# A change to a kernel

A Trainium2 kernel in raw Bass. Each change is traced through the code before it is run; then its result is given, and at the end why.

## The inputs

From the reference program:

~~~python
kernel_name = 'mk_macaron_d1_jaxref_r8_05fe4f'
~~~

The reference program's inputs, by name, type and shape:

~~~text
L0_attn_x: float32 [8, 512, 128]
L0_attn_Wq: float32 [128, 128]
L0_attn_Wk: float32 [128, 64]
L0_attn_Wv: float32 [128, 64]
L0_attn_Wo: float32 [128, 128]
L0_attn_head_scales: float32 [8]
L0_attn_head_dirs: float32 [8, 3]
L0_ffn_gate_w: float32 [16, 128]
L0_ffn_w1: float32 [16, 128, 512]
L0_ffn_w2: float32 [16, 512, 128]
~~~

## The kernel

This version passes the check below. Parts that the changes do not touch are left out, as marked.

~~~python
from contextlib import ExitStack
import numpy as np
import concourse.bass as bass
from concourse import mybir
F32 = mybir.dt.float32
BF16 = mybir.dt.bfloat16
I32 = mybir.dt.int32
ALU = mybir.AluOpType
ACT = mybir.ActivationFunctionType
X = mybir.AxisListType.X
P = 128
B, T, D = 8, 512, 128
TOKENS = B * T
TILES = TOKENS // P
TB = T // P
H, KV, HD = 8, 4, 16
G = H // KV
SINKS = 4
E, FF = 16, 512
# ... lines 20 to 23 left out
FC = FF // P
# ... lines 25 to 33 left out
SG = 32
SR = G * SG
PAYS = 4
def constants():
# ... lines 38 to 40 left out
    def add(name, a):
        a = np.ascontiguousarray(a, np.float32).reshape(P, -1)
        tabs[name] = a
        cols[name] = a.shape[1]
# ... lines 45 to 54 left out
    row = np.arange(P)[:, None]
    sink_of = np.where(np.arange(SR) % SG < KV * SINKS, np.arange(SR) % SINKS, -1)
    own_kv = (row % SG // SINKS) == np.arange(KV)[None, :]
# ... lines 58 to 84 left out
        self.sem, self.base, self.local, self.turn = sem, 0, 0, None
    def enter(self, turn, per):
        self.base, self.local, self.turn, self.per = self.value(), 0, turn, per
    def leave(self, turns):
        assert self.local == self.per, (self.sem, self.local, self.per)
        self.base, self.local, self.turn = self.base + turns * self.per, 0, None
# ... lines 91 to 96 left out
class Bank:
    def __init__(self):
        self.last = None
    def take(self, eng, i, sem, reads, wait=lambda eng, s, value: eng.wait_ge(s, value)):
        if self.last is not None:
            s, value, at = self.last
            v = value(at if isinstance(at, int) == isinstance(i, int) else i - 1)
            if not isinstance(v, int) or v > 0:
                wait(eng, s, v)
        self.last = (sem, reads, i)
# ... lines 107 to 109 left out
def macaron(nc, x, Wq, Wk, Wv, Wo, head_scales, head_dirs, gate_w, w1, w2, out):
# ... lines 111 to 124 left out
    with ctx:
        def sb(name, shape, dt=F32):
            return ctx.enter_context(nc.sbuf_tensor(name, shape, dt))
        def sem(name):
            return ctx.enter_context(nc.semaphore(name))
        cft = sb("cft", [P, cf.shape[1]])
        cht = sb("cht", [P, ch.shape[1]], BF16)
        tab = {k: cft[:, a:b] for k, (a, b) in at.items()}
        tab16 = {k: cht[:, a:b] for k, (a, b) in ath.items()}
        ident, identb = tab["ident"], tab16["identb"]
# ... lines 135 to 139 left out
        wo = sb("wo", [P, D])
# ... lines 141 to 150 left out
        veps_b = sb("veps", [P, B, TB])
        rstd_b = sb("rstd", [P, B, TB])
        mv, veps, rstd = ([a[:, b] for b in range(B)] for a in (mv_b, veps_b, rstd_b))
        nbias = sb("nbias", [P, TB])
        xn = sb("xn", [P, TB, D])
# ... lines 156 to 179 left out
        astats = sb("astats", [P, TB, 6])
        amv = sb("amv", [P, TB, 2])
        aveps = sb("aveps", [P, TB])
        arstd = sb("arstd", [P, TB])
        anbias = sb("anbias", [P, TB])
        an = sb("an", [P, TB, D])
        anT = sb("anT", [P, TB, P])
        qkv = sb("qkv", [P, TB, H + KV, HD])
        vall = sb("vall", [P, TILES, KV, HD])
        vaug = sb("vaug", [P, TB, KV, 2 * HD])
# ... lines 190 to 194 left out
        qkT = sb("qkT", [P, TB, G + 1, P])
        qmT = [sb(f"qmT{i}", [P, G, P]) for i in range(2)]
        kd = [sb(f"kd{i}", [P, KV, SINKS]) for i in range(2)]
        mx = sb("mx", [P, H])
        junk = sb("junk", [P, H, 2 * P], BF16)
        nsink = sb("nsink", [P, H])
# ... lines 201 to 207 stand in the diff
        on = sb("on", [P, D])
        oT = sb("oT", [P, P])
        sc = [ctx.enter_context(nc.psum_tensor(f"sc{i}", [P, 2, 512], F32)) for i in range(2)]
        b4, b5, b6, b7 = (ctx.enter_context(nc.psum_tensor(f"b{i}", [P, 512], F32)) for i in (4, 5, 6, 7))
        hid = [sc[0][:, 0, 0:CAP], sc[0][:, 1, 0:CAP], sc[1][:, 0, 0:CAP], sc[1][:, 1, 0:CAP]]
        yps = [b6[:, 0:CAP], b7[:, 0:CAP]]
# ... lines 214 to 219 left out
        x1_in = sem("x1_in")
# ... lines 221 to 229 left out
        r_var = sem("r_var")
        r_rstd = sem("r_rstd")
        r_shift = sem("r_shift")
        r_xn = sem("r_xn")
# ... lines 234 to 254 left out
        a_var = sem("a_var")
        a_rstd = sem("a_rstd")
        a_shift = sem("a_shift")
        a_xn = sem("a_xn")
        a_turned = sem("a_turned")
        a_xnT = sem("a_xnT")
        a_qkv = sem("a_qkv")
        a_qkv_copied = sem("a_qkv_copied")
        a_roped = sem("a_roped")
# ... lines 264 to 267 left out
        a_vs = sem("a_vs")
        a_vsink = sem("a_vsink")
        qk_turned = sem("qk_turned")
        qk_copied = sem("qk_copied")
        v_copied = sem("v_copied")
        s_ready = sem("s_ready")
        s_maxed = sem("s_maxed")
        sink_ready = sem("sink_ready")
        nm_ready = sem("nm_ready")
        nm_turned = sem("nm_turned")
        nm_copied = sem("nm_copied")
        sinks_cleared = sem("sinks_cleared")
        ps_diff = sem("ps_diff")
        ps_exp = sem("ps_exp")
        ps_turned = sem("ps_turned")
        ps_copied = sem("ps_copied")
        st_ready = sem("st_ready")
        st_exp = sem("st_exp")
        pv_ready = sem("pv_ready")
        u_copied = sem("u_copied")
        u_turned = sem("u_turned")
        o_normed = sem("o_normed")
        o_turned = sem("o_turned")
        o_copied = sem("o_copied")
        wo_ready = sem("wo_ready")
        x_added = sem("x_added")
        N_WEIGHTS = 8
        ST = TB - 1
        def wait(eng, s, value):
            if not isinstance(value, int) or value > 0:
                eng.wait_ge(s, value)
# ... lines 299 to 304 left out
        def has(i, n):
            return not isinstance(i, int) or 0 <= i < n
# ... lines 307 to 331 left out
        HALVES = (range(0, TB // 2), range(TB // 2, TB))
        LAST = 2 * B - 1
        def scattered_of(b):
            return scattered[b % PAYS], 16 * TB * ((B + b) // PAYS)
        def tiles(n, k):
            return xall[:, bass.ds(n, k), :]
        def rotate(v, link, bb, u, done):
            half, h = HD // 2, H + KV
# ... lines 340 to 420 left out
        def _(pe):
            mm, turn = nc.tensor.matmul, nc.tensor.transpose
            bank4, bank5, bank6, bank7 = Bank(), Bank(), Bank(), Bank()
            def warm(n, into=sc[1][:, 1, :]):
                for _ in range(n):
                    mm(into, identb, cht[:, 0:512], start=True, stop=True)
# ... lines 427 to 429 left out
            def r_turn(g, i, g_of, bank, ps, normed, ts=range(TB)):
                bank.take(pe, i, r_xnT, lambda i: g_of(i) + 1)
                for t in ts:
                    pe.wait_ge(r_xn, normed + (t + 1))
                    last = turn(ps[:, P * t:P * (t + 1)], xn[:, t, :], ident)
                last.then_inc(r_turned, 1)
            def r_logit(g, i, g_of, bank, ps, ts=range(TB)):
                pe.wait_ge(r_xnT, g + 1)
                bank.take(pe, i, r_diff, lambda i: g_of(i) + 1)
                for t in ts:
                    last = mm(ps[:, E * t:E * (t + 1)], xnT[:, t, :], gwT[:, :], start=(t == ts[0]), stop=(t == ts[-1]), skip_group_check=True)
                last.then_inc(r_logits, 1)
            def r_ranks(g, i, g_of, bank, ps, ts=range(TB)):
                n = len(ts)
                pe.wait_ge(r_onehot, g + 1)
                bank.take(pe, i, r_based, lambda i: g_of(i) + 1)
                mm(ps[:, 0:n * E], tab16["upto"], onehot[:, ts[0]:ts[0] + n].rearrange("p t e -> p (t e)"), start=True, stop=False, skip_group_check=True)
                for t in range(n):
                    last = mm(ps[:, E * (t + 1):E * (n + 1)].rearrange("p (t e) -> p t e", e=E), tab16["ones"],
                              onehot[:, ts[0] + t:ts[0] + t + 1, :].to_broadcast([P, n - t, E]), start=False, stop=(t == n - 1), skip_group_check=True)
                last.then_inc(r_rank, 1)
# ... lines 451 to 459 left out
            def experts(phase):
                g0 = PAIRS * phase
                def turn_in(p):
                    g = p + g0
                    wait(pe, e_rows, (max(g - 2, g0) if isinstance(p, int) else g - 2) * PC)
                    for c in range(PC):
                        pe.wait_ge(e_xn, g * PC + (c + 1))
                        last = turn(b4[:, P * c:P * (c + 1)] if c < 4 else b5[:, 0:P], en[:, c, :], ident)
# ... lines 468 to 477 left out
                def down(p, a):
# ... lines 479 to 481 left out
                    for f in range(FC):
                        pe.wait_ge(e_gelu, (g * 2 + a) * FC + f + 1)
                        last = mm(yps[a], w2s[a][:, f, :], hT[a][:, f, :], start=(f == 0), stop=(f == FC - 1))
                    last.then_inc(e_yps[a], 1)
                def turn_back(p):
# ... lines 487 to 493 left out
                    for c in range(PC):
                        last = turn(b4[:, P * c:P * (c + 1)] if c < 4 else b5[:, 0:P], yT[:, c, :], ident)
# ... lines 496 to 513 left out
                pe.wait_ge(scattered[PAYS - 1], 16 * TB * (B // PAYS) * (1 + phase))
                warm(8)
                sweep(pe, step, -1, E_LO, E_HI, PAIRS + 1)
            bank4.drain(pe, 0)
            bank5.drain(pe, 0)
            bank6.drain(pe, 0)
            bank7.drain(pe, 0)
            experts(0)
            pe.wait_ge(e_gelu, 2 * PAIRS * FC)
            pe.wait_ge(e_rows, PAIRS * PC)
            for a in range(2):
                pe.wait_ge(e_yT[a], PAIRS)
            pe.wait_ge(weights_in, 16 * N_WEIGHTS)
            pe.wait_ge(weights_scaled, 1)
# ... lines 528 to 548 stand in the diff
            def masks(n, t, h, more):
                if more:
                    pe.wait_ge(s_maxed, (n + 1) * 2 + h + 1)
                lo = 0 if t else 1
                for jj in range(2):
                    bank = sc[h][:, jj, :].rearrange("p (b g q) -> p b g q", b=2, g=G)
                    mm(bank[:, lo:], identb, tab16["turned_window"].rearrange("p (b q) -> p b q", b=2)[:, lo:].unsqueeze(2).to_broadcast([P, 2 - lo, G, P]),
                       start=True, stop=False, skip_group_check=True)
# ... lines 557 to 562 stand in the diff
                bank = sc[j // 2][:, j % 2, :].rearrange("p (g k) -> p g k", g=G)
                return mm(bank[:, g, lo:2 * P], qkT[at, t, g, :], qkT[at, t - 1:t + 1, G, :] if t else qkT[at, t, G, :],
                          start=(g == 0), stop=(g == G - 1), skip_group_check=True)
            def turned_score(n, t, j, kb):
                at = slice(PITCH * j, PITCH * j + KR)
                bank = sc[j // 2][:, j % 2, :].rearrange("p (b g q) -> p b g q", b=2, g=G)
                return mm(bank[:, kb], qkT[at, t - 1 + kb, G, :], qmT[n % 2][at, :, :], start=False, stop=(kb == 1), skip_group_check=True)
            def cross(n, t, h, m, u):
                if has(n, TILES):
                    scores_wait(n, h)
                if has(m, TILES):
                    pe.wait_ge(nm_copied, m + 1)
# ... lines 575 to 584 left out
            def sink_scores(t, b):
                b0 = b
                bank7.take(pe, b, ps_diff, lambda b: b * ST + t)
                cols = b7[:, 0:H * SINKS].rearrange("p (h s) -> p h s", s=SINKS)
                if t == 1:
                    mm(cols, identb, tab16["sink1"].unsqueeze(1).to_broadcast([P, H, SINKS]), start=True, stop=False, skip_group_check=True)
                pe.wait_ge(a_sinks, b0 + 1)
# ... lines 592 to 607 stand in the diff
                mm(b7[0:SR, 0:P], tab["repeat"][0:SINKS, :],
                   vaug[0:SINKS, 0].rearrange("p j c -> p (j c)"), start=True, stop=True).then_inc(a_vs, 1)
# ... lines 610 to 615 stand in the diff
                    for j in range(KV):
                        last = mm(b5[2 * HD * j:2 * HD * (j + 1), 0:G * P], vaug[:, t - 1 + kb, j, :],
                                  probs[t % 2][:, j, kb].rearrange("p g q -> p (g q)"),
                                  start=(kb == first), stop=(t == 0 and kb == 1), skip_group_check=True)
                if not t:
                    last.then_inc(pv_ready, 1)
# ... lines 622 to 707 stand in the diff
                warm(2, b5[:, :])
                r_logit(late[1], B, lambda i: late[1], bank_l, logits, HALVES[1])
                r_ranks(late[1], B, lambda i: late[1], bank_r, ranks, HALVES[1])
            for b in range(-3, B):
                step(b)
            closing()
            pe.wait_ge(st_exp, 2 * TILES)
            pe.wait_ge(u_copied, TILES)
            bank4.drain(pe, 0)
            bank6.drain(pe, 0)
            bank7.drain(pe, 0)
            experts(1)
        @block.scalar
        def _(act):
            act.wait_ge(gw_turned, 1)
            nc.scalar.copy(gwT[:, :], b6[:, 0:E]).then_inc(gw_copied, 1)
            def normalise(n0, dst, r, nb, done, which=range(TB)):
                for t in which:
                    nc.scalar.activation(dst[:, t, :], tiles(n0 + t, 1).rearrange("p a d -> p (a d)"), ACT.Identity,
                                         scale=r[:, t:t + 1], bias=nb[:, t:t + 1]).then_inc(done, 1)
# ... lines 728 to 730 left out
            def r_copy(g, ps=b4, ts=range(TB)):
                act.wait_ge(r_turned, g + 1)
                wait(act, r_logits, min(g, LAST))
                nc.scalar.copy(xnT[:, ts[0]:ts[-1] + 1].rearrange("p t c -> p (t c)"), ps[:, P * ts[0]:P * (ts[-1] + 1)]).then_inc(r_xnT, 1)
            def r_exps(g, ts=range(TB)):
                act.wait_ge(r_diff, g + 1)
                some = slice(ts[0], ts[-1] + 1)
                nc.scalar.activation(lexp[:, some].rearrange("p t e -> p (t e)"), ldiff[:, some].rearrange("p t e -> p (t e)"), ACT.Exp).then_inc(r_exp, 1)
            def r_pay(b, ts=range(TB)):
                act.wait_ge(*scattered_of(b))
                nc.scalar.copy(pay[b % PAYS][:, ts[0]:ts[-1] + 1, 0:D], tiles(b * TB + ts[0], len(ts))).then_inc(r_payx, 1)
# ... lines 742 to 779 left out
            def a_norm_wait(bb):
                wait_apart(act, a_turned, bb)
                wait_apart(act, a_shift, bb + 1)
            def qkv_copy(bb, half):
                act.wait_ge(a_qkv, bb * 2 + half + 1)
                wait(act, a_roped, bb * 2 - 1)
                if bb == 1 and not half:
                    act.wait_ge(a_first, 1)
                ps = b6[:, :].rearrange("p (u h d) -> p u h d", u=2, d=HD)
                nc.scalar.copy(qkv[:, 2 * half:2 * half + 2], ps[:, :, 0:H + KV])
                nc.scalar.copy(vall[:, bass.ds(bb * TB + 2 * half, 2)].rearrange("p u k d -> p u (k d)"),
                               b6[:, :].rearrange("p (u c) -> p u c", u=2)[:, :, D + KV * HD:]).then_inc(a_qkv_copied, 1)
            def sums_copy(f):
                act.wait_ge(pv_ready, f + 1)
                wait(act, u_turned, f)
                nc.scalar.copy(ou[:].rearrange("p g q -> p (g q)"), b5[:, 0:G * P]).then_inc(u_copied, 1)
# ... lines 796 to 803 stand in the diff
                nc.scalar.copy(oT[:, :], b4[:, 0:P]).then_inc(o_copied, 1)
            def qk_copy(d, td):
                act.wait_ge(qk_turned, d + 1)
                nc.scalar.copy(qkT[:, td].rearrange("p i q -> p (i q)"), b4[:, 0:(G + 1) * P]).then_inc(qk_copied, 1)
            def exps(k, t, h):
                act.wait_ge(st_ready, k * 2 + h + 1)
                wait(act, pv_ready, k - 1)
# ... lines 811 to 813 left out
                else:
                    nc.scalar.activation(probs[0][:, 2 * h:2 * h + 2, 1].rearrange("p j g q -> p j (g q)"),
                                         sc[h][:, :, G * P:2 * G * P], ACT.Exp).then_inc(st_exp, 1)
            def max_copy(c, tc):
                act.wait_ge(nm_turned, c + 1)
                nc.scalar.copy(qmT[c % 2][:].rearrange("p g q -> p (g q)"), b6[:, 0:G * P]).then_inc(nm_copied, 1)
            def sink_exps(tc, b):
                act.wait_ge(ps_diff, b * ST + tc)
                wait(act, ps_turned, b * ST + tc - 2)
                nc.scalar.activation(psk[tc % 2][:, :, 0:KV * SINKS].rearrange("p g (k s) -> p g k s", s=SINKS),
                                     psd[:].rearrange("p (g k) s -> p g k s", g=G), ACT.Exp).then_inc(ps_exp, 1)
            def anT_copy(bb):
                act.wait_ge(a_turned, bb + 1)
                wait(act, a_qkv, bb * 2)
                nc.scalar.copy(anT[:].rearrange("p t c -> p (t c)"), b6[:, :]).then_inc(a_xnT, 1)
# ... lines 829 to 885 stand in the diff
                normalise((B - 1) * TB, xn, rstd[1], nbias, r_xn, HALVES[1])
                r_copy(LAST + 1, turned, HALVES[1])
                r_exps(LAST + 1, HALVES[1])
                r_pay(B - 1, HALVES[1])
            for b in range(-3, B):
                step(b)
# ... lines 892 to 894 left out
        def _(dve):
            v = nc.vector
            chain = Count(vec_chain)
            def link(ins, wait=wait):
                ins.then_inc(vec_chain, 1)
                wait(dve, vec_chain, chain.up())
# ... lines 901 to 908 left out
            def means(n0, st, m, ve, done, ts=range(TB)):
# ... lines 910 to 920 left out
            def r_shift_of(g, s, ts=range(TB)):
                dve.wait_ge(r_rstd, g + 1)
                wait(dve, r_xn, min(g, LAST) * TB)
                shift(mv[s], rstd[s], nbias, r_shift, ts)
            def r_route(g, s, n, before, ps, ts=range(TB)):
# ... lines 926 to 942 left out
            def r_place(g, s, ps=b7, ts=range(TB)):
# ... lines 944 to 984 left out
            def experts(phase):
# ... lines 986 to 999 left out
                def add_back(p, u, before):
                    g = p + g0
                    wait(dve, e_scattered[u], before * (16 * PC))
# ... lines 1003 to 1005 left out
                    for c in range(PC):
                        v.scalar_tensor_tensor(yrow[u][:, c, :], b4[:, P * c:P * (c + 1)] if c < 4 else b5[:, 0:P],
                                               r[:, c, WEIGHT:WEIGHT + 1], r[:, c, 0:D], ALU.mult, ALU.add).then_inc(e_rows, 1)
# ... lines 1009 to 1013 left out
                        add_back(p - 1, (u + 1) % 2, j + (u - 1) + g0 // 2)
                sweep2(dve, step, -1, E2_LO, E2_HI, PAIRS + 1)
            experts(0)
            dve.wait_ge(weights_in, 16 * N_WEIGHTS)
            v.tensor_scalar(wqkv[:, 0:D], wqkv[:, 0:D], SCALE, None, ALU.mult)
            v.tensor_scalar(hs4[:, :].rearrange("p (g j) -> p g j", g=G), hs_in[:, :].rearrange("p (j g) -> p g j", g=G), 1.0 / SCALE, None, ALU.mult).then_inc(weights_scaled, 1)
# ... lines 1020 to 1025 stand in the diff
                    head = KV * (i % G) + 2 * h + i // G
                    ins = v.tensor_tensor_reduce(junk[:, H // 2 * h + i, lo:], sc[h][:, i // G, 2 * P * (i % G) + lo:2 * P * (i % G + 1)], tab16["window"][:, lo:],
                                                 scale=1.0, scalar=MASKED, op0=ALU.add, op1=ALU.max, accum_out=mx[:, head:head + 1])
                ins.then_inc(s_maxed, 1)
            sinks = b7[:, 0:H * SINKS].rearrange("p (h s) -> p h s", s=SINKS)
            def split_max(n, t, b):
                dve.wait_ge(s_maxed, n * 2 + 2)
                most = qk[n // TB % QBUF][:, t, 0:H, HD]
                if t:
                    dve.wait_ge(sink_ready, b * ST + t)
# ... lines 1036 to 1039 left out
                ins.then_inc(nm_ready, 1)
            def sink_diff(t, b):
                wait(dve, ps_exp, b * ST + t - 1)
                dve.wait_ge(nm_ready, b * TB + t + 1)
                v.tensor_tensor(psd[:], sinks, qk[b % QBUF][:, t, 0:H, HD].unsqueeze(2).to_broadcast([P, H, SINKS]), ALU.add).then_inc(ps_diff, 1)
            def bend(bb, ts):
# ... lines 1046 to 1052 left out
                v.tensor_tensor(q3, q3, dprod[:, ts], ALU.add).then_inc(a_bent, 1)
            def first_batch():
                dve.wait_ge(q_cleared, 2 * QBUF)
                dve.wait_ge(a_qkv_copied, 1)
                rotate(v, link, 0, 0, a_first)
                dve.wait_ge(a_first, 1)
                bend(0, slice(0, TB // 2))
                dve.wait_ge(a_roped, 1)
                bend(0, slice(TB // 2, TB))
# ... lines 1062 to 1071 stand in the diff
                                rden[:].unsqueeze(3).to_broadcast([P, G, KV, HD]), ALU.mult).then_inc(o_normed, 1)
            def r_means_half(h):
# ... lines 1074 to 1133 stand in the diff
                r_route(LAST + 1, (B - 1) % PAYS, 1, scattered_of(B - 1)[1], logits, ts=HALVES[1])
                r_place(LAST + 1, (B - 1) % PAYS, ranks, HALVES[1])
            for b in range(-3, B):
                step(b)
            closing()
            experts(1)
        @block.gpsimd
        def _(pool):
            gp = nc.gpsimd
# ... lines 1143 to 1146 left out
            gp.memset(fresh[:, :, 0:TOKEN], 0.0).then_inc(fresh_made, 1)
            gp.memset(fresh[:, :, TOKEN], NOWHERE).then_inc(fresh_made, 1)
# ... lines 1149 to 1153 left out
            def rstds(g, ve, r, var, done):
                pool.wait_ge(var, g + 1)
                gp.tensor_tensor(r[:, :], ve[:, :], nhalf[:, 0], ALU.pow).then_inc(done, 1)
# ... lines 1157 to 1159 left out
            def scatter(g, s, phase, which=range(TB)):
                wait_apart(pool, r_slots, g + 1)
                wait_apart(pool, r_payx, g + 1)
                for t in which:
                    gp.indirect_dma_start(out=slots_d[phase], out_offset=bass.IndirectOffsetOnAxis(ap=slot_i[s][:, t:t + 1], axis=0),
                                          in_=pay[s][:, t, :], in_offset=None, bounds_check=E * CAP - 1, oob_is_err=False).then_inc(scattered[s], 16)
# ... lines 1166 to 1190 left out
            def rope(bb, u):
                if u or bb:
                    pool.wait_ge(q_cleared, 2 * QBUF)
                    wait(pool, nm_turned, (bb - QBUF + 1) * TB)
                    pool.wait_ge(a_qkv_copied, bb * 2 + u + 1)
                    rotate(gp, link, bb, u, a_roped)
            def sink_keys(bb):
                pool.wait_ge(qk_copied, bb * TB + 1)
                wait(pool, sink_ready, (bb - 1) * ST)
                gp.tensor_tensor(kd[bb % 2][:], qkT[:, 0, G, 0:SINKS].unsqueeze(1).to_broadcast([P, KV, SINKS]),
                                 tab["own_rows"].unsqueeze(2).to_broadcast([P, KV, SINKS]), ALU.mult).then_inc(a_sinks, 1)
            def step(b):
# ... lines 1203 to 1230 stand in the diff
                gp.tensor_tensor(rstd[1][:, ts[0]:ts[-1] + 1], veps[1][:, ts[0]:ts[-1] + 1], nhalf[:, 0, ts[0]:ts[-1] + 1], ALU.pow).then_inc(r_rstd, 1)
            def closing():
                rstds_of_half(0)
                scatter(LAST - 1, (B - 2) % PAYS, 1, (0, 1, 2))
                rstds_of_half(1)
                scatter(LAST - 1, (B - 2) % PAYS, 1, (3,))
# ... lines 1237 to 1260 left out
~~~

## The check

Each version is built for the chip and then run in the instruction-level simulator with its race detector on. The run must end, and the outputs must be finite and agree with the reference within bounds. A version can fail by a data race, a semaphore race, a deadlock, NaN or inf, wrong values, a read of memory that it has not written, or a refusal by the build. The simulator fills memory that was never written with NaN and refuses most reads of bytes that still belong to an earlier tile. The race detector takes semaphore waits and drains, with what follows from them, as order. Queue order serves between TensorE's matmuls and transposes, except in the row-tile case below; on another engine it does not order a compute instruction's write after an earlier compute instruction's read, whatever the distance. It also counts as data races, when nothing orders them, two engines on one PSUM bank and 32-partition quadrant, reads included; two matmuls from different row tiles of one tiling mode into one bank and quadrant; and two Pool instructions in which different Q7 cores both read or both write the same 16 partitions, the cores being counted from each operand's start partition. A wait on an engine's compute instruction covers its earlier compute instructions. Most reads of SBUF or PSUM bytes last written under another tensor's name are refused, padding included.

## Change 1, to the kernel above

~~~diff
--- before.py
+++ after.py
@@ -201,7 +201,7 @@
         psd = sb("psd", [P, H, SINKS])
         psk = [sb(f"psk{i}", [P, G, SG]) for i in range(2)]
         pskT = sb("pskT", [SR, G, P])
-        vsink = sb("vsink", [SR, P])
+        vsink = [sb(f"vsink{i}", [SR, P]) for i in range(2)]
         probs = [sb(f"probs{i}", [P, KV, 2, G, P]) for i in range(2)]
         ou = sb("ou", [P, G, P])
         rden = sb("rden", [P, G, KV])
@@ -528,21 +528,26 @@
             pe.wait_ge(x1_in, 16)
             warm(8)
             def a_turn(bb, b):
-                bank6.take(pe, b, a_xnT, lambda b: b + 4)
+                bank6.take(pe, bb, a_xnT, lambda bb: bb + 1)
                 for t in range(TB):
                     pe.wait_ge(a_xn, bb * TB + (t + 1))
                     last = turn(b6[:, P * t:P * (t + 1)], an[:, t, :], ident)
                 last.then_inc(a_turned, 1)
             def a_project(bb, b, half):
                 pe.wait_ge(a_xnT, bb + 1)
-                bank6.take(pe, b, a_qkv_copied, lambda b: (b + 2) * 2 + half + 1)
+                bank6.take(pe, bb, a_qkv_copied, lambda bb: bb * 2 + half + 1)
                 for u in range(2):
                     last = mm(b6[:, 2 * D * u:2 * D * (u + 1)], anT[:, 2 * half + u, :], wqkv[:, :],
                               start=(u == 0), stop=(u == 1), skip_group_check=True)
                 last.then_inc(a_qkv, 1)
-            def turn_qk(n, t, bb, b, d):
+            def turn_sinks(n, t, bb):
+                bank4.take(pe, n, ps_copied, lambda n: bb * ST + t)
+                pe.wait_ge(ps_exp, bb * ST + t)
+                turn(b4[0:SR, (G + 1) * P:(G + 2) * P], psk[t % 2][:].rearrange("p g r -> p (g r)"), ident).then_inc(ps_turned, 1)
+            def turn_qk(n, t, bb, alone):
                 pe.wait_ge(a_bent, bb + 2 if bb else t // 2 + 1)
-                bank4.take(pe, b, qk_copied, lambda b: b * TB + d + 1)
+                if alone:
+                    bank4.take(pe, n, qk_copied, lambda n: n + 1)
                 for i in range(G + 1):
                     last = turn(b4[:, P * i:P * (i + 1)], qk[bb % QBUF][:, t, KV * i:KV * (i + 1), :].rearrange("p j w -> p (j w)"), ident)
                 last.then_inc(qk_turned, 1)
@@ -557,6 +562,8 @@
             def scores_wait(n, h):
                 pe.wait_ge(qk_copied, n + 1)
                 wait(pe, st_exp, n * 2 + h - 3)
+                if n == 1 and h == 0:
+                    pe.wait_ge(s_maxed, 1)
             def score(t, j, g):
                 lo = 0 if t else P
                 at = slice(PITCH * j, PITCH * j + HD)
@@ -592,16 +599,12 @@
                 for g in range(G):
                     last = mm(cols[:, KV * g:KV * (g + 1)], qkT[:, t, g, :], kd[b0 % 2][:, :, :], start=(t > 1 and g == 0), stop=(g == G - 1), skip_group_check=True)
                 last.then_inc(sink_ready, 1)
-            def turn_max(n, b, d):
+            def turn_max(n):
                 pe.wait_ge(nm_ready, n + 1)
-                bank6.take(pe, b, nm_copied, lambda b: b * TB + d + 1)
+                bank6.take(pe, n, nm_copied, lambda n: n + 1)
                 for g in range(G):
                     last = turn(b6[:, P * g:P * (g + 1)], qk[n // TB % QBUF][:, n % TB, KV * g:KV * (g + 1), :].rearrange("p j w -> p (j w)"), ident)
                 last.then_inc(nm_turned, 1)
-            def turn_sinks(t, bb, b):
-                pe.wait_ge(ps_exp, bb * ST + t)
-                bank6.take(pe, b, ps_copied, lambda b: b * ST + t if t < ST else b * ST)
-                turn(b6[0:SR, 0:P], psk[t % 2][:].rearrange("p g r -> p (g r)"), ident).then_inc(ps_turned, 1)
             def sink_values(b):
                 bank7.take(pe, b, a_vsink, lambda b: b + 1, wait_apart)
                 pe.wait_ge(v_copied, b * TB + 1)
@@ -610,6 +613,7 @@
             def values(n, t):
                 pe.wait_ge(v_copied, n + 1)
                 wait(pe, u_copied, n)
+                wait(pe, o_normed, n)
                 pe.wait_ge(st_exp, n * 2 + 2)
                 first = 0 if t else 1
                 for kb in range(first, 2):
@@ -622,86 +626,88 @@
             def sink_product(t, bb):
                 pe.wait_ge(ps_copied, bb * ST + t)
                 pe.wait_ge(a_vsink, bb + 1)
-                mm(b5[:, 0:G * P], vsink[:, :], pskT[:].rearrange("r g q -> r (g q)"), start=False, stop=True, skip_group_check=True).then_inc(pv_ready, 1)
-            def turn_sums(n, b, d):
+                mm(b5[:, 0:G * P], vsink[bb % 2][:, :], pskT[:].rearrange("r g q -> r (g q)"), start=False, stop=True, skip_group_check=True).then_inc(pv_ready, 1)
+            def turn_sums(n):
                 pe.wait_ge(u_copied, n + 1)
-                bank6.take(pe, b, o_normed, lambda b: b * TB + d + 1)
                 for g in range(G):
-                    last = turn(b6[:, P * g:P * (g + 1)], ou[:, g, :], ident)
+                    last = turn(b5[:, P * (G + g):P * (G + g + 1)], ou[:, g, :], ident)
                 last.then_inc(u_turned, 1)
-            def turn_out(n, b, d):
+            def turn_out(n):
                 pe.wait_ge(o_normed, n + 1)
-                bank4.take(pe, b, o_copied, lambda b: b * TB + d + 1)
+                bank4.take(pe, n, o_copied, lambda n: n + 1)
                 turn(b4[:, 0:P], on[:, :], ident).then_inc(o_turned, 1)
-            def project(n, b, d):
-                pe.wait_ge(o_copied, n + 1)
-                bank7.take(pe, b, x_added, lambda b: b * TB + d + 1)
-                mm(b7[:, 0:D], oT[:, :], wo[:, :], start=True, stop=True).then_inc(wo_ready, 1)
+            def project(n):
+                bank4.take(pe, n, x_added, lambda n: n + 1)
+                mm(b4[:, 0:D], oT[:, :], wo[:, :], start=True, stop=True).then_inc(wo_ready, 1)
             def step(b):
                 for t in range(TB):
                     k = b * TB + t
                     c, d, e, f = k + 1, k + 2, k - 1, k - 2
                     tc, td, te = (t + 1) % TB, (t + 2) % TB, (t - 1) % TB
                     be, bd = b + (t - 1) // TB, b + (t + 2) // TB
-                    if t == 1 and has(b, B):
-                        sink_values(b)
+                    sinks_too = has(e, TILES) and te
                     if has(e, TILES):
                         masks(e, te, 1, has(k, TILES))
                     cross(c, tc, 0, e, te)
+                    if has(k, TILES):
+                        turn_max(k)
+                    if has(f, TILES):
+                        turn_sums(f)
+                    if sinks_too:
+                        turn_sinks(e, te, be)
+                    if has(d, TILES):
+                        turn_qk(d, td, bd, not sinks_too)
+                    if t == 3 and has(b - 2, B):
+                        r_ranks(b - 2 + B, b, lambda i: i - 2 + B, bank7, b7)
                     if has(c, TILES) and tc:
                         sink_scores(tc, b)
-                    if has(e, TILES) and te:
-                        turn_sinks(te, be, b)
-                    if has(d, TILES):
-                        turn_qk(d, td, bd, b, t + 2)
-                    if has(f, TILES):
-                        turn_sums(f, b, t - 2)
-                    if has(e, TILES):
-                        values(e, te)
+                    if t == 0 and has(b + 2, B):
+                        a_project(b + 2, b, 0)
+                    if t == 1 and has(b - 2, B):
+                        r_logit(b - 2 + B, b, lambda i: i - 2 + B, bank6, b6)
+                    if t == 3 and has(b + 3, B):
+                        a_turn(b + 3, b)
+                        if isinstance(b, int) and b < -1:
+                            warm(2 if b == -3 else 5)
                     if has(k, TILES):
                         masks(k, t, 0, has(c, TILES))
                     cross(c, tc, 1, k, t)
                     if has(f, TILES):
-                        turn_out(f, b, t - 2)
-                    if has(e, TILES) and te:
+                        turn_out(f)
+                    if has(e, TILES):
+                        values(e, te)
+                    if sinks_too:
                         sink_product(te, be)
+                    if t == 1 and has(b + 2, B):
+                        a_project(b + 2, b, 1)
+                        if isinstance(b, int) and b == -2:
+                            warm(5)
                     if has(f, TILES):
-                        project(f, b, t - 2)
-                    if t < 2 and has(b + 2, B):
-                        a_project(b + 2, b, t)
-                        if t == 1 and isinstance(b, int) and b == -2:
-                            warm(5)
+                        project(f)
                     if t == 0 and has(b - 2, B):
-                        r_logit(b - 2 + B, b, lambda i: i - 2 + B, bank7, b7)
-                    if t == 2 and has(b - 2, B):
-                        r_ranks(b - 2 + B, b, lambda i: i - 2 + B, bank7, b7)
-                    if has(c, TILES):
-                        turn_max(c, b, t + 1)
-                    if t == 3 and has(b - 1, B):
-                        r_turn(b - 1 + B, b, lambda i: i - 1 + B, bank4, b4, (b - 1 + B) * TB)
-                    if t == 3 and has(b + 3, B):
-                        a_turn(b + 3, b)
-                        if isinstance(b, int) and b < -1:
-                            warm(2 if b == -3 else 5)
+                        r_turn(b - 2 + B, b, lambda i: i - 2 + B, bank6, b6, (b - 2 + B) * TB)
+                    if t == 3 and has(b + 1, B):
+                        sink_values(b + 1)
             def closing():
                 full, late = LAST - 1, (LAST, LAST + 1)
                 masks(TILES - 1, TB - 1, 1, False)
                 cross(TILES, 0, 0, TILES - 1, TB - 1)
-                turn_sinks(ST, B - 1, B)
-                r_logit(full, B, lambda i: full, bank7, b7)
-                turn_sums(TILES - 2, B, -2)
+                turn_sums(TILES - 2)
+                turn_sinks(TILES - 1, TB - 1, B - 1)
+                r_turn(full, B, lambda i: full, bank6, b6, full * TB)
+                turn_out(TILES - 2)
                 values(TILES - 1, TB - 1)
                 sink_product(TB - 1, B - 1)
+                r_logit(full, B, lambda i: full, bank7, b7)
                 turned, logits, ranks = sc[1][:, 0, :], sc[0][:, 0, :], sc[0][:, 1, :]
                 bank_t, bank_l, bank_r = Bank(), Bank(), Bank()
+                project(TILES - 2)
+                turn_sums(TILES - 1)
                 r_ranks(full, B, lambda i: full, bank_r, ranks)
-                turn_out(TILES - 2, B, -2)
+                turn_out(TILES - 1)
                 r_turn(late[0], B, lambda i: late[0], bank_t, turned, LAST * TB, HALVES[0])
-                project(TILES - 2, B, -2)
-                turn_sums(TILES - 1, B, -1)
+                project(TILES - 1)
                 r_logit(late[0], B, lambda i: late[0], bank_l, logits, HALVES[0])
-                turn_out(TILES - 1, B, -1)
-                project(TILES - 1, B, -1)
                 r_ranks(late[0], B, lambda i: late[0], bank_r, ranks, HALVES[0])
                 warm(6, b5[:, :])
                 r_turn(late[1], B, lambda i: late[1], bank_t, turned, LAST * TB, HALVES[1])
@@ -796,8 +802,8 @@
             def sinks_copy(e, turned):
                 act.wait_ge(ps_turned, turned)
                 wait(act, pv_ready, e)
-                nc.scalar.copy(pskT[0:SG, 0, :], b6[0:SG, 0:P])
-                nc.scalar.copy(pskT[SG:SR, 1, :], b6[SG:SR, 0:P]).then_inc(ps_copied, 1)
+                nc.scalar.copy(pskT[0:SG, 0, :], b4[0:SG, (G + 1) * P:(G + 2) * P])
+                nc.scalar.copy(pskT[SG:SR, 1, :], b4[SG:SR, (G + 1) * P:(G + 2) * P]).then_inc(ps_copied, 1)
             def out_copy(f):
                 act.wait_ge(o_turned, f + 1)
                 wait(act, wo_ready, f)
@@ -829,57 +835,60 @@
             def step(b):
                 for t in range(TB):
                     k = b * TB + t
-                    c, d, e, f = k + 1, k + 2, k - 1, k - 2
-                    tc, td, te = (t + 1) % TB, (t + 2) % TB, (t - 1) % TB
-                    if has(f, TILES):
-                        sums_copy(f)
+                    d, e, f = k + 2, k - 1, k - 2
+                    td, te = (t + 2) % TB, (t - 1) % TB
                     if has(e, TILES):
                         exps(e, te, 1)
+                    if has(k, TILES):
+                        max_copy(k, t)
                     if has(d, TILES):
                         qk_copy(d, td)
                     if has(e, TILES) and te:
                         sinks_copy(e, (b + (t - 1) // TB) * ST + te)
+                    if has(k, TILES) and t:
+                        sink_exps(t, b)
+                    if t == 3 and has(b + 3, B):
+                        anT_copy(b + 3)
+                    if t == 0 and has(b - 2, B):
+                        normalise((b - 2) * TB, xn, rstd[0], nbias, r_xn, (2, 3))
+                    if has(k, TILES):
+                        exps(k, t, 0)
+                    if t == 0 and has(b + 2, B):
+                        qkv_copy(b + 2, 0)
+                    if has(f, TILES):
+                        out_copy(f)
+                    if has(e, TILES):
+                        sums_copy(e)
+                    if t == 1 and has(b + 2, B):
+                        qkv_copy(b + 2, 1)
+                    if t == 1 and has(b - 2, B):
+                        r_exps(b - 2 + B)
+                    if t == 1 and has(b + 3, B):
+                        a_norm_wait(b + 3)
+                        normalise((b + 3) * TB, an, arstd, anbias, a_xn, (0, 1))
+                    if t == 2 and has(b - 2, B):
+                        r_pay(b - 2)
+                    if t == 2 and has(b + 3, B):
+                        normalise((b + 3) * TB, an, arstd, anbias, a_xn, (2, 3))
                     if t == 3 and has(b - 1, B):
                         r_norm_wait(b - 1 + B)
                         normalise((b - 1) * TB, xn, rstd[0], nbias, r_xn, (0, 1))
-                    if t == 2 and has(b + 3, B):
-                        a_norm_wait(b + 3)
-                        normalise((b + 3) * TB, an, arstd, anbias, a_xn, (0, 1))
-                    if has(k, TILES):
-                        exps(k, t, 0)
-                    if has(f, TILES):
-                        out_copy(f)
-                    if t == 3 and has(b - 1, B):
-                        normalise((b - 1) * TB, xn, rstd[0], nbias, r_xn, (2, 3))
                     if t == 0 and has(b - 2, B):
-                        r_exps(b - 2 + B)
-                    if t < 2 and has(b + 2, B):
-                        qkv_copy(b + 2, t)
-                    if has(c, TILES) and tc:
-                        sink_exps(tc, b)
-                    if has(c, TILES):
-                        max_copy(c, tc)
-                    if t == 2 and has(b + 3, B):
-                        normalise((b + 3) * TB, an, arstd, anbias, a_xn, (2, 3))
-                    if t == 0 and has(b - 2, B):
-                        r_pay(b - 2)
-                    if t == 3 and has(b - 1, B):
-                        r_copy(b - 1 + B)
-                    if t == 3 and has(b + 3, B):
-                        anT_copy(b + 3)
+                        r_copy(b - 2 + B, b6)
             def closing():
                 turned = sc[1][:, 0, :]
-                sums_copy(TILES - 2)
                 exps(TILES - 1, TB - 1, 1)
                 sinks_copy(TILES - 1, B * ST)
+                normalise((B - 2) * TB, xn, rstd[0], nbias, r_xn, (2, 3))
+                r_copy(LAST - 1, b6)
+                out_copy(TILES - 2)
+                sums_copy(TILES - 1)
                 r_exps(LAST - 1)
                 r_pay(B - 2)
                 r_norm_wait(LAST)
                 normalise((B - 1) * TB, xn, rstd[1], nbias, r_xn, HALVES[0])
-                out_copy(TILES - 2)
+                out_copy(TILES - 1)
                 r_copy(LAST, turned, HALVES[0])
-                sums_copy(TILES - 1)
-                out_copy(TILES - 1)
                 r_exps(LAST, HALVES[0])
                 r_pay(B - 1, HALVES[0])
                 r_norm_wait(LAST + 1)
@@ -1020,6 +1029,8 @@
             dve.wait_ge(weights_scaled, 1)
             fresh_ranks()
             def maxima(n, t, h):
+                if t == 1 and h == 0:
+                    dve.wait_ge(nm_ready, n)
                 wait_apart(dve, s_ready, n * 2 + h + 1)
                 lo = 0 if t else P
                 for i in range(H // 2):
@@ -1062,10 +1073,10 @@
             def add(n):
                 dve.wait_ge(wo_ready, n + 1)
                 xf = tiles(n, 1).rearrange("p a d -> p (a d)")
-                v.tensor_tensor(xf, b7[:, 0:D], xf, ALU.add).then_inc(x_added, 1)
+                v.tensor_tensor(xf, b4[:, 0:D], xf, ALU.add).then_inc(x_added, 1)
             def output(n):
                 dve.wait_ge(u_turned, n + 1)
-                o5 = b6[:, 0:G * P].rearrange("p (g j u d) -> p g j u d", g=G, u=2, d=HD)
+                o5 = b5[:, G * P:2 * G * P].rearrange("p (g j u d) -> p g j u d", g=G, u=2, d=HD)
                 link(v.reciprocal(rden[:], o5[:, :, :, 1, 0]))
                 wait(dve, o_turned, n)
                 v.tensor_tensor(on[:, :].rearrange("p (j g d) -> p g j d", g=G, d=HD), o5[:, :, :, 0],
@@ -1074,60 +1085,62 @@
                 dve.wait_ge(x_added, (B - 1) * TB + HALVES[h][-1] + 1)
                 dve.wait_ge(r_xn, LAST * TB)
                 means((B - 1) * TB, stats, mv[1], veps[1], r_var, HALVES[h])
+            def sink_rows(bb):
+                dve.wait_ge(a_vs, bb + 1)
+                wait(dve, pv_ready, (bb - 1) * TB)
+                v.tensor_tensor(vsink[bb % 2][:, :], b7[0:SR, 0:P], tab["own_kv"][0:SR, :], ALU.mult).then_inc(a_vsink, 1)
             def step(b):
                 for t in range(TB):
                     k = b * TB + t
                     c, f = k + 1, k - 2
-                    if t == 2 and has(b + 3, B):
+                    tc = (t + 1) % TB
+                    if has(c, TILES):
+                        maxima(c, tc, 0)
+                    if has(f, TILES):
+                        output(f)
+                    if t == 1 and has(b + 3, B):
                         dve.wait_ge(a_rstd, b + 4)
                         shift(amv, arstd, anbias, a_shift)
-                    if t == 1 and has(b, B):
-                        dve.wait_ge(a_vs, b + 1)
-                        wait(dve, pv_ready, b * TB)
-                        v.tensor_tensor(vsink[:, :], b7[0:SR, 0:P], tab["own_kv"][0:SR, :], ALU.mult).then_inc(a_vsink, 1)
+                    if t == 1 and b == -2:
+                        first_batch()
+                    if t == 1 and has(b - 2, B):
+                        r_route(b - 2 + B, (b - 2) % PAYS, 0, scattered_of(b - 2)[1], b6)
+                    if t == 3 and has(b - 2, B):
+                        r_place(b - 2 + B, (b - 2) % PAYS)
                     if has(c, TILES):
-                        maxima(c, (t + 1) % TB, 0)
-                    if t == 3 and b == -2:
-                        first_batch()
+                        maxima(c, tc, 1)
+                        split_max(c, tc, b)
+                    if has(c, TILES) and tc:
+                        sink_diff(tc, b)
                     if t == 3 and has(b - 1, B):
                         r_shift_of(b - 1 + B, 0)
                     if has(f, TILES):
-                        output(f)
-                    if has(c, TILES):
-                        maxima(c, (t + 1) % TB, 1)
-                    if has(c, TILES):
-                        split_max(c, (t + 1) % TB, b)
-                    if has(c, TILES) and (t + 1) % TB:
-                        sink_diff(t + 1, b)
-                    if has(f, TILES):
                         add(f)
-                    if t == 3 and b > -2 and has(b + 2, B):
-                        dve.wait_ge(a_roped, (b + 2) * 2 + 1)
-                        bend(b + 2, slice(0, TB))
+                    if t == 0 and has(b + 3, B):
+                        dve.wait_ge(x1_in, (b + 4) * 16)
+                        wait(dve, a_xn, (b + 3) * TB)
+                        means((b + 3) * TB, astats, amv, aveps, a_var)
+                    if t == 0 and b >= 0 and has(b + 1, B):
+                        dve.wait_ge(a_roped, (b + 1) * 2 + 1)
+                        bend(b + 1, slice(0, TB))
                     if t == 2 and has(b - 1, B):
                         dve.wait_ge(x_added, b * TB)
                         dve.wait_ge(r_xn, (b - 1 + B) * TB)
                         means((b - 1) * TB, stats, mv[0], veps[0], r_var)
-                    if t == 2 and has(b - 2, B):
-                        r_place(b - 2 + B, (b - 2) % PAYS)
-                    if t == 0 and has(b - 2, B):
-                        r_route(b - 2 + B, (b - 2) % PAYS, 0, scattered_of(b - 2)[1], b7)
-                    if t == 1 and has(b + 3, B):
-                        dve.wait_ge(x1_in, (b + 4) * 16)
-                        wait(dve, a_xn, (b + 3) * TB)
-                        means((b + 3) * TB, astats, amv, aveps, a_var)
+                    if t == 3 and has(b + 1, B):
+                        sink_rows(b + 1)
                 if b == B - 1:
                     r_means_half(0)
             def closing():
                 logits, ranks = sc[0][:, 0, :], sc[0][:, 1, :]
+                output(TILES - 2)
+                r_shift_of(LAST, 1, HALVES[0])
                 r_route(LAST - 1, (B - 2) % PAYS, 0, scattered_of(B - 2)[1], b7)
-                r_shift_of(LAST, 1, HALVES[0])
-                output(TILES - 2)
-                r_place(LAST - 1, (B - 2) % PAYS, ranks)
                 add(TILES - 2)
                 output(TILES - 1)
+                r_place(LAST - 1, (B - 2) % PAYS, ranks)
+                add(TILES - 1)
                 r_route(LAST, (B - 1) % PAYS, 1, scattered_of(B - 1)[1], logits, ts=HALVES[0])
-                add(TILES - 1)
                 r_means_half(1)
                 r_place(LAST, (B - 1) % PAYS, ranks, HALVES[0])
                 r_shift_of(LAST + 1, 1, HALVES[1])
@@ -1203,28 +1216,28 @@
                 for t in range(TB):
                     k = b * TB + t
                     d = k + 2
-                    if t < 3 and 0 <= b - 3:
-                        scatter(b - 3 + B, (b - 3) % PAYS, 1, (t + 1,))
-                    if t == 3 and isinstance(b, int) and b == 1:
+                    if t == 0 and b == 3:
                         pool.wait_ge(fresh_out[1], 16 * PAIRS)
-                    if t == 2 and has(b - 1, B):
-                        rstds(b - 1 + B, veps[0], rstd[0], r_var, r_rstd)
                     if t == 1 and has(b + 3, B):
                         rstds(b + 3, aveps, arstd, a_var, a_rstd)
+                    if t == 3 and has(b - 1, B):
+                        rstds(b - 1 + B, veps[0], rstd[0], r_var, r_rstd)
+                    if 0 <= b - 3:
+                        scatter(b - 3 + B, (b - 3) % PAYS, 1, (t,))
+                    if t == 2 and has(b + 1, B):
+                        sink_keys(b + 1)
+                    if has(d, TILES):
+                        pool.wait_ge(a_qkv_copied, (b + (t + 2) // TB) * 2 + 2)
+                        wait(pool, pv_ready, k)
+                        gp.tensor_copy(vaug[:, (t + 2) % TB, :, 0:HD], vall[:, bass.ds(d, 1)].rearrange("p a k d -> p (a k) d")).then_inc(v_copied, 1)
                     if t == 1 and has(b + 2, B):
                         wait(pool, nm_ready, k + 2)
                         rope(b + 2, 0)
                     if t == 2 and has(b + 2, B):
                         wait(pool, nm_ready, k + 2)
                         rope(b + 2, 1)
-                    if t == 3 and has(b - 2, B):
-                        scatter(b - 2 + B, (b - 2) % PAYS, 1, (0,) if b < B - 1 else range(TB))
-                    if has(d, TILES):
-                        pool.wait_ge(a_qkv_copied, (b + (t + 2) // TB) * 2 + 2)
-                        wait(pool, pv_ready, k)
-                        gp.tensor_copy(vaug[:, (t + 2) % TB, :, 0:HD], vall[:, bass.ds(d, 1)].rearrange("p a k d -> p (a k) d")).then_inc(v_copied, 1)
-                    if t == 2 and has(b + 1, B):
-                        sink_keys(b + 1)
+                    if t == 3 and b == B - 1:
+                        scatter(b - 2 + B, (b - 2) % PAYS, 1)
             def rstds_of_half(h):
                 ts = HALVES[h]
                 pool.wait_ge(r_var, LAST + h + 1)
~~~

### Trace

1. Hunks in order.
- `vsink`: two `[64, 128]` fp32 buffers.
- `a_turn`, `a_project`: b6 take values now follow `bb`.
- `turn_sinks`: output moves from b6 to `b4[0:64, 384:512]`; `turn_qk` takes bank 4 only when `alone`.
- `scores_wait`: an `s_maxed` wait for n = 1.
- `turn_max`: now tile k, on b6.
- `values`: an `o_normed` wait. `turn_sums`: to `b5[:, 256:512]`.
- `project`: b7 to b4, explicit `o_copied` wait removed.
- PE, ACT, DVE and Pool `step` and `closing`: reordered; router turn and logit go to b6; `sink_values`/`sink_rows` run one batch ahead at t = 3.
- `maxima`: a `nm_ready` wait at t = 1.

2. Bank 4, middle trip b=2, t=2 (k=10, d=12, e=9, f=8, te=1). `turn_sinks(9)` takes the bank after `project(7)`, so it waits `x_added` >= 8. `turn_qk(12)` then writes columns 0:384 without a take. Could ACT read columns 384:512 while PE still writes? ACT issues `qk_copy(12)` first, which waits `qk_turned` 13, so both PE writes are finished before either read. `turn_out(8)` then waits `ps_copied` 2*3+1 = 7; that copy follows `qk_copy` on ACT, so the wait covers both reads. With te = 0 `alone` is true, and `qk_copied` d+1 serves.

3. Removed `pe.wait_ge(o_copied, n + 1)` in `project`: the last taker is `turn_out(n)` with `o_copied`, value n+1, so the take issues the same wait. It orders both the b4 overwrite and the read of `oT`.

4. Bank 5: DVE `output(f)` reads the upper half while `values(e)` writes the lower half. `wait(pe, o_normed, n)` with n = e = f+1 requires `output(f)` finished. `turn_sums(f)` waits `u_copied` f+1, so ACT has left the bank. A transpose clears the bank's bits, but that group's sums are already copied; the following `values` opens with `start`, and nothing intrudes before `sink_product`.
`rden` is overwritten by `output(f+1)` after `u_turned` f+2; PE issued that turn after `turn_out(f)` had waited `o_normed` f+1, which closes the write after read.

5. Bank 6. At t=0: `turn_max(k)`, `a_project(.,0)`, `r_turn`. At t=1: `turn_max`, `r_logit`, `a_project(.,1)`. At t=3: `turn_max`, `a_turn`. Each take waits the last reader: `nm_copied`, `a_qkv_copied`, `r_xnT`, `r_diff`, `a_xnT`. Can half 1 at t=1 wait on `r_diff` for ever? DVE runs `r_route` before `maxima(c, tc, 1)`, and its logits leave PE before `masks(k, t, 0)`. No circle there.

6. Bank 7: `sink_scores` at t=0..2, `r_ranks` at t=3, then `sink_values(b+1)`. At b=2 `r_ranks` waits `ps_diff` 9, `sink_values(3)` waits `r_based` 11 and `v_copied` 13; Pool copies tile 12 at t=2. The next `sink_scores` waits `a_vsink` through the bank record. `r_place` precedes `sink_rows` on DVE.

7. `vsink[bb % 2]`: `sink_rows(bb)` overwrites what batch bb-2 used; its last product makes `pv_ready` 4(bb-1), exactly the value waited. `sink_product` waits `a_vsink` bb+1, so it does not read unwritten bytes.

8. Score banks at the start. At k=-1 tile 0's scores enter sc[0] and sc[1]. At k=0 `cross(1, 1, 0, -1, 3)` overwrites sc[0] before any mask; the new `s_maxed` >= 1 covers `maxima(0,0)`. The other half waits `nm_copied` 1, which follows `split_max(0)` and hence `maxima(0,1)`. For n=2, h=0 the `st_exp` wait is 1, which is `exps(0,0)`.

9. `mx` is overwritten by the next tile's `maxima`. After tiles with tc != 0, `sink_diff` has waited `nm_ready`. After tc = 0 there is no `sink_diff`; the new `dve.wait_ge(nm_ready, n)` at t == 1 supplies it.

10. Sink staging: `psk[1]` serves t=3 and then t=1 of the next batch, while `sink_exps(1, b)` waits only `ps_turned` 3b-1. Is the t=3 turn still reading? `sinks_copy` at ACT t=0 waited `ps_turned` 3b earlier in the stream, so it is ordered.

11. `qkT` slot of tile f is rewritten by `qk_copy(d)`. Its last PE reader, `turned_score(e)` in the first `cross`, precedes `turn_qk(d)`, so `qk_turned` covers it. `vaug` for d reuses tile k-2's slot; `pv_ready` k covers `values(k-2)` and `values(k-1)`. `qmT[k % 2]` was read by tile f before `turn_max(k)`.

12. Start of the projection line: at b=-2 ACT copies tile pairs 0 and 1 at t=0 and t=1. DVE `first_batch` at t=1 waits `a_roped` 1; Pool's `rope(0,1)` at t=2 needs `a_qkv_copied` 2, which PE and ACT give without DVE. Later, `bend(b+1)` at t=0 precedes `turn_qk` at t=2. `sink_keys(b+1)` at t=2 waits `qk_copied` 4b+5, supplied the same step. QBUF's value is left out; `rope` waits `nm_turned` for its buffer.

13. Router line: `means` at t=2 waits `x_added` 4b (done at t=1) and all earlier `r_xn`, protecting `veps`, `rstd[0]` and the statistics. Pool powers at t=3, DVE shifts, ACT normalises two tiles, and two more at the next t=0 before `r_turn`. Scatters start at b=3 after `fresh_out[1]`, and batch 5 goes out at b=7, t=3; batch 6 is in `closing`.

14. End: DVE's `r_means_half(0)` waits `r_xn` 60, made by ACT only in `closing`. A cycle with `output(30)`? ACT first needs `turn_sinks(31)`; PE reaches it after `turn_sums(30)` with `u_copied` 31 and `x_added` 30, both already made. So ACT normalises and DVE continues.
Then `output(30)` frees `values(31)`; `r_route(14)` frees `r_ranks(full)`; `output(31)` frees `turn_out(31)` before `r_place`. The fresh `bank_r` has no record, but `values(31)` waited `st_exp` 64, so the score banks are quiet. `warm(6, b5)` follows `turn_out(31)`, which waited `o_normed` 32.

15. Weighing: no fault was found. The riskiest new accesses are the shared b4 write without a take, closed by `qk_copy` preceding `sinks_copy` with its `qk_turned` wait, and b5's two halves, closed by `wait(pe, o_normed, n)`. What remains uncertain lies in bodies left out, such as `r_norm_wait` and `r_route`. The forecast is a pass.

Verdict before the run: it passes the check (chance of passing: 80 in 100).

### Result

The version passed the check. It also gave the right result on a Trainium2 chip.

## Why change 1 passed

A near version failed with a data race:

~~~text
RaceCondition: Single-core race (core 0)
WRITE(mx) without proper synchronization with prior op READ(mx) which is DVE instruction #411, but this WRITE is only synchronized with DVE instructions through #410.
Prior Instruction I-5521 : DVE TensorScalarPtr wait:S[s_maxed]>=2 out=[dt.float32@qk0_set+16:[[1536, 128], [32, 8]]] in=[dt.float32@mx_set:[[8, 128], [1, 8]], -1] op0=AluOpType.mult reverse0=False op1=AluOpType.bypass reverse1=False apply_transpose=False is_tensor_scalar_addr=False is_scalar_tensor_tensor=False is_tensor_tensor_scan=False negate_second_output=False  update:S[nm_ready]++1
[cut]
~~~

From that version to this one:

~~~diff
--- before.py
+++ after.py
@@ -1030,4 +1030,6 @@
             fresh_ranks()
             def maxima(n, t, h):
+                if t == 1 and h == 0:
+                    dve.wait_ge(nm_ready, n)
                 wait_apart(dve, s_ready, n * 2 + h + 1)
                 lo = 0 if t else P
~~~

The easiest place to break is `mx`, which each tile overwrites. `split_max` reads it and increments `nm_ready`; the next tile's `maxima(.., 0)` writes it from the same DVE queue. The rule, from the check, is that queue order on this engine does not order a write after an earlier read.

For most tiles `sink_diff` supplies the wait, `dve.wait_ge(nm_ready, b * TB + t + 1)`. It is skipped when `(t + 1) % TB` is 0, so nothing on DVE waits for tile 0's read before tile 1's write.

In the old order PE ran `turn_max(c, ...)`, with its `nm_ready` wait, before the next `cross`, so `s_ready` carried that order to DVE. Now `cross(c, tc, 0, e, te)` precedes `turn_max(k)`, and `s_ready` no longer does. The added `if t == 1 and h == 0: dve.wait_ge(nm_ready, n)` restores it: n = 1 asks for one increment, made by `split_max(0)`.

The near version lacks only that line. Its message names the read, I-5521, waiting `s_maxed` >= 2, which is tile 0's `n * 2 + 2`. It shows synchronization only through #410, one short of #411. The write is likely `maxima(1, 1, 0)`; the message does not name it.

The trace in hindsight. Step 9 decided it: it names the missing `sink_diff` after tc = 0 and the line that replaces it, though not that moving `turn_max` removed the old protection.

Step 6 is false in one number: "`sink_values(3)` waits `r_based` 11". The record is left by `r_ranks` with i = 2, so its value is 2 - 2 + 8 + 1 = 9; the order argued there stands. Step 1 says too much in its last line but one: the diff leaves Pool's `closing` unchanged, and PE's `closing` keeps `r_logit(full, ...)` on b7.

The pass settles, for the simulator, the doubts on `QBUF` in step 12 and on the left-out `r_norm_wait` and `r_route` bodies in step 15. Step 15 ranks b4 and b5 as riskiest; the near version's failure was on `mx`.

To carry over. When a reorder moves a PE instruction's wait past the matmuls that signal another engine, list what that signal used to order there, including a write after a read on one DVE queue, and check the loop trips where a conditional wait is skipped.
